# Window attention: V bias moved from a PSUM matmul to a Pool addition after mixing, and the transposed row maximum moved into the V/inverse PSUM bank, with the step order and waits rearranged to match

A Trainium2 kernel in raw Bass, reviewed for correctness before it was run.

## The reference

~~~python
import numpy as np
import jax
import jax.numpy as jnp
def _softmax(x, axis=-1):
    return jax.nn.softmax(x, axis=axis)
def _gelu(x):
    return jax.nn.gelu(x, approximate=True)
def _silu(x):
    return jax.nn.silu(x)
def _sigmoid(x):
    return jax.nn.sigmoid(x)
def _layernorm(x, axis=-1, eps=1e-05):
    m = jnp.mean(x, axis=axis, keepdims=True)
    v = jnp.var(x, axis=axis, keepdims=True)
    return (x - m) / jnp.sqrt(v + eps)
def _scatter_add(tgt, idx, src, axis=0):
    return tgt.at[idx].add(src)
def _segment_sum(src, seg, n):
    return jax.ops.segment_sum(src, seg, n)
kernel_name = 'mk_conv_preact_d1_conv_nchw256_r2_e9e849'
def setup_inputs(seed: int=0):
    np.random.seed(seed)
    _w = jnp.asarray
    def _rec_inputs():
        import jax
        import jax.numpy as jnp
        _gk = jax.random.key(seed)
        x = -8.268e-05 + 0.9999 * jax.random.normal(jax.random.fold_in(_gk, 1), (4, 128, 112, 112), jnp.float32)
        return x
    x = _rec_inputs()
    def _L0_conv_setup():
        import jax, jax.numpy as jnp
        import numpy as np
        WS = 7
        HEADS = 8
        SHIFT = WS // 2
        key = jax.random.key(seed)
        k1, k2, k3 = jax.random.split(key, 3)
        B, C, H, W = (4, 128, 112, 112)
        x = jax.random.normal(k1, (B, C, H, W), dtype=jnp.float32)
        w_qkv = jax.random.normal(k2, (3 * C, C), dtype=jnp.float32) * (1.0 / np.sqrt(C))
        b_qkv = jax.random.normal(k3, (3 * C,), dtype=jnp.float32) * 0.02
        return {'x': x, 'w_qkv': w_qkv, 'b_qkv': b_qkv}
    _L0_conv_all = _L0_conv_setup()
    _L0_conv_in = {k: v for k, v in _L0_conv_all.items() if k in ('w_qkv', 'b_qkv')}
    del _L0_conv_all
    return {'x': x, 'L0_conv_w_qkv': _L0_conv_in['w_qkv'], 'L0_conv_b_qkv': _L0_conv_in['b_qkv']}
def reference(x, L0_conv_w_qkv, L0_conv_b_qkv):
    import jax
    import jax.numpy as jnp
    def _L0_conv_ref(x, w_qkv, b_qkv):
        import jax, jax.numpy as jnp
        import numpy as np
        WS = 7
        HEADS = 8
        SHIFT = WS // 2
        B, C, H, W = x.shape
        hd = C // HEADS
        Hn, Wn = (H // WS, W // WS)
        xs = jnp.roll(x, (-SHIFT, -SHIFT), axis=(-2, -1))
        qkv = jnp.einsum('bchw,oc->bohw', xs, w_qkv) + b_qkv[None, :, None, None]
        w = qkv.reshape(B, 3, HEADS, hd, Hn, WS, Wn, WS)
        w = jnp.transpose(w, (1, 0, 4, 6, 2, 5, 7, 3))
        w = w.reshape(3, B, Hn, Wn, HEADS, WS * WS, hd)
        q, k, v = (w[0], w[1], w[2])
        scale = 1.0 / np.sqrt(hd)
        scores = jnp.einsum('bxyhqd,bxyhkd->bxyhqk', q, k) * scale
        attn = jax.nn.softmax(scores, axis=-1)
        out = jnp.einsum('bxyhqk,bxyhkd->bxyhqd', attn, v)
        out = out.reshape(B, Hn, Wn, HEADS, WS, WS, hd)
        out = jnp.transpose(out, (0, 3, 6, 1, 4, 2, 5))
        out = out.reshape(B, C, H, W)
        out = jnp.roll(out, (SHIFT, SHIFT), axis=(-2, -1))
        return out
    def _gn(v, G=32, eps=1e-05):
        B_, C_, H_, W_ = v.shape
        g = v.reshape(B_, G, C_ // G, H_, W_)
        m = jnp.mean(g, axis=(2, 3, 4), keepdims=True)
        s = jnp.var(g, axis=(2, 3, 4), keepdims=True)
        return ((g - m) / jnp.sqrt(s + eps)).reshape(v.shape)
    def _ln_c(v, eps=1e-06):
        m = jnp.mean(v, axis=1, keepdims=True)
        s = jnp.var(v, axis=1, keepdims=True)
        return (v - m) / jnp.sqrt(s + eps)
    def _ln_t(v, eps=1e-05):
        m = jnp.mean(v, axis=-1, keepdims=True)
        s = jnp.var(v, axis=-1, keepdims=True)
        return (v - m) / jnp.sqrt(s + eps)
    def _to_tokens(v):
        B_, C_, H_, W_ = v.shape
        return v.reshape(B_, C_, H_ * W_).transpose(0, 2, 1)
    def _from_tokens(t, like):
        B_, C_, H_, W_ = like.shape
        return t.transpose(0, 2, 1).reshape(B_, C_, H_, W_)
    x = x + _L0_conv_ref(_gn(x), L0_conv_w_qkv, L0_conv_b_qkv)
    return x
_drawn_inputs = setup_inputs
def setup_inputs(seed=0):
    import zlib
    import numpy as np
    out = dict(_drawn_inputs(seed))
    spreads = {}
    factors = {}
    for name, (base, spread) in spreads.items():
        noise = np.random.default_rng([zlib.crc32(name.encode()), seed]).standard_normal(out[name].shape)
        drawn = base * np.exp(spread * noise) if base else spread * noise
        out[name] = jnp.asarray(drawn.astype(out[name].dtype))
    for name, factor in factors.items():
        out[name] = (out[name] * factor).astype(out[name].dtype)
    return out
~~~

## The kernel before

This version passed the check below.

Parts that the change does not touch are left out, as marked.

~~~python
import numpy as np
import concourse.bass as bass
from concourse import mybir
from contextlib import ExitStack
B, C, H, W = 4, 128, 112, 112
WS, SHIFT, HEADS, GN_GROUPS = 7, 3, 8, 32
HD = C // HEADS
PER = C // GN_GROUPS
EPS = 1e-5
TOK = WS * WS
BANDS = H // WS
NW = W // WS
GW = NW // 2
GT = GW * TOK
HP = HEADS // 2
PC = 2 * HD
QP = TOK + 1
ROWS2 = 2 * QP
PITCH = 64
PAIRS = GW // 2
BAND = WS * W
SLOTS = 2 * BANDS
GROUPS = B * BANDS * 2
STAT = 448
CHUNKS = H * W // STAT
Q_LEN = GW * ROWS2
Q_PAD = 128 - ROWS2
PIECES = 7
NEWTON = 3
X_SCALE, W_SCALE = 2.0, 64.0
R_SCALE = 64.0
def window_attention(nc, x, w_qkv, b_qkv, out):
    f32, f16, bf16, i32 = mybir.dt.float32, mybir.dt.float16, mybir.dt.bfloat16, mybir.dt.int32
    ALU, ACT, AX = mybir.AluOpType, mybir.ActivationFunctionType, mybir.AxisListType
# ... lines 35 to 37 left out
    with ctx:
        def sb(name, shape, dt=f32):
            return ctx.enter_context(nc.sbuf_tensor(name, shape, dt))
        def sem(name):
            return ctx.enter_context(nc.semaphore(name))
# ... lines 43 to 58 left out
        mixed = sb("mixed", [C, 2, GW, TOK])
        stage = sb("stage", [C, 2 * BAND])
        w_nat = sb("w_nat", [C, 3, C])
        w_t = sb("w_t", [C, 3, C])
        w_hi, w_lo = sb("w_hi", [C, 3, C], f16), sb("w_lo", [C, 3, C], f16)
        bias = sb("bias", [C, 3])
        bias_line = sb("bias_line", [PC + 1, C])
        bias_rows = sb("bias_rows", [C, C], f16)
        ones_rows = sb("ones_rows", [C, 2, PITCH], f16)
        ident = sb("ident", [C, C])
        ident16 = sb("ident16", [C, ROWS2], bf16)
        even_odd = sb("even_odd", [C, 2])
        window_of = sb("window_of", [C, GW])
        slot_of = sb("slot_of", [C, GW])
        row_side = sb("row_side", [C, 2])
# ... lines 74 to 91 left out
        half_bits = sb("half_bits", [C, 8], i32)
        agg = sb("agg", [C, 2])
        mean_c, rstd_c = sb("mean_c", [C, 32]), sb("rstd_c", [C, 32])
        shift_c = sb("shift_c", [C, 1])
        psum = ctx.enter_context(nc.psum_tensor("psum", [128, 8, 512], f32))
        ROW_BANKS, COL_BANKS, OUT_BANKS = slice(0, 2), (slice(6, 8), slice(2, 4)), slice(6, 8)
        NEG_BANK, SUM_BANK, QK_BANK, V_BANK, INV_BANK = 0, 3, 4, 5, 5
        PLACE = [w // 2 + PAIRS * (w % 2) for w in range(GW)]
        SPARE_SUM = slice(PAIRS * ROWS2, PAIRS * ROWS2 + TOK)
        SPARE = slice(PAIRS * ROWS2, (PAIRS + 1) * ROWS2)
        loaded0 = [sem(f"loaded_first_{n}") for n in range(PIECES)]
        loaded = [None] + [sem(f"loaded_image_{b}") for b in range(1, B)]
        w_loaded, stored = sem("w_loaded"), sem("stored")
        consts, sized, fitted = sem("consts"), sem("sized"), sem("fitted")
        line_loaded, line_ready = sem("line_loaded"), sem("line_ready")
        ident_made, copies_made, picks_found, picks_made = (sem(n) for n in ("ident_made", "copies_made", "picks_found", "picks_made"))
        w_transposed, w_scaled, w_split, scales_ready = (sem(n) for n in ("w_transposed", "w_scaled", "w_split", "scales_ready"))
        pool_chain, dve_chain, agg_chain = sem("pool_chain"), sem("dve_chain"), sem("agg_chain")
        stats_done, norm_ready = sem("stats_done"), sem("norm_ready")
        waited, waited_sp, waited_pe = sem("waited"), sem("waited_sp"), sem("waited_pe")
        xn_ready, x_high, x_split = sem("xn_ready"), sem("x_high"), sem("x_split")
        k_mm, q_mm, v_mm = sem("k_mm"), sem("q_mm"), sem("v_mm")
# ... lines 114 to 122 left out
        even_done, join_done, mixed_done, add_done = (sem(n) for n in ("even_done", "join_done", "mixed_done", "add_done"))
        def wait(engine, semaphore, count):
            if not isinstance(count, int) or count > 0:
                engine.wait_ge(semaphore, count)
        def in_windows(flat, first, n):
            rows = flat.rearrange("p (r c) -> p r c", c=W)[:, :, first:first + n * WS]
            return rows.rearrange("p r (w c) -> p w r c", c=WS)
        def pieces(half):
            if half == 0:
                return [(0, GW, 0, WS, SHIFT)]
# ... lines 133 to 145 left out
        def _(sp):
            sp.dma_start(w_nat[:, :, :], w_qkv.rearrange("(j o) c -> o j c", j=3)).then_inc(w_loaded, 16)
            sp.dma_start(bias[:, :], b_qkv.rearrange("(j o) -> o j", j=3), allow_slow_non_contiguous=True).then_inc(w_loaded, 16)
            def load_rows(b, row, n, semaphore, slot_row):
                sp.dma_start(image[:, slot_row * W:(slot_row + n) * W],
                             x_v[b, :, row * W:(row + n) * W]).then_inc(semaphore, 16)
            rows = H // PIECES
            for n in range(PIECES - 1):
                load_rows(0, n * rows + SHIFT, rows, loaded0[n], n * rows)
            load_rows(0, H - rows + SHIFT, rows - SHIFT, loaded0[PIECES - 1], H - rows)
            load_rows(0, 0, SHIFT, loaded0[PIECES - 1], H - SHIFT)
            for row in (0, PC):
                sp.dma_start(bias_line[row:row + 1, :], b_qkv[2 * C:3 * C].rearrange("(o c) -> o c", o=1)).then_inc(line_loaded, 16)
            load_rows(1, SHIFT, H - SHIFT, loaded[1], H)
            load_rows(1, 0, SHIFT, loaded[1], 2 * H - SHIFT)
            def store_band(b, y):
                t = b * BANDS + y
                sp.wait_ge(add_done, 2 * t + 2)
                sp.sem_inc(waited_sp, 1)
                at = (y & 1) * BAND
                top = (WS - SHIFT) * W
# ... lines 167 to 171 left out
            def load_band(b_static, y):
                at = (b_static % 2) * BANDS * BAND + y * BAND
                top = (WS - SHIFT) * W
                slot = image[:, bass.ds(at, BAND)]
                sp.dma_start(slot[:, 0:top], x_v[b_static, :, bass.ds((y * WS + SHIFT) * W, top)]).then_inc(loaded[b_static], 16)
                sp.dma_start(slot[:, top:BAND], x_v[b_static, :, bass.ds(((y + 1) & (BANDS - 1)) * BAND, BAND - top)]
                             ).then_inc(loaded[b_static], 16)
            def wait_stored(b, y):
                sp.wait_ge(stored, 32 * (b * BANDS + y) + 32)
                sp.sem_inc(waited_sp, 1)
            for b in range(2):
                with sp.Fori(0, BANDS) as y:
                    store_band(b, y)
                    load_band(b + 2, y)
                    sp.wait_ge(loaded[b + 2], 32 * y + 32)
                    wait_stored(b, y)
            with sp.Fori(2, B) as b:
# ... lines 189 to 194 left out
        def _(pool):
            nc.gpsimd.memset(ident[:, :], 0.0).then_inc(pool_chain, 1)
            pool.wait_ge(pool_chain, 1)
            nc.gpsimd.affine_select(out=ident[:, :], in_=ident[:, :], compare_op=ALU.not_equal, fill=1.0, base=0,
                                    pattern=[[-1, C]], channel_multiplier=1).then_inc(ident_made, 1)
            pool.wait_ge(sized, 1)
            nc.gpsimd.partition_all_reduce(size_all[:, :], size[:, :], C, bass.bass_isa.ReduceOp.max).then_inc(sized, 1)
            nc.gpsimd.memset(same_head[:, :, :], 0.0).then_inc(consts, 1)
            pool.wait_ge(consts, 1)
            for c in range(HP):
                for e in range(2):
                    at = c * PC + e * HD
                    nc.gpsimd.memset(same_head[c * PC:(c + 1) * PC, e, at:at + HD], 1.0).then_inc(consts, 1)
                pool.wait_ge(consts, 2 * c + 3)
            nc.gpsimd.memset(k_hi[:, :, :, TOK:PITCH], 0.0).then_inc(consts, 1)
            nc.gpsimd.memset(k_lo[:, :, :, TOK:PITCH], 0.0).then_inc(consts, 1)
            nc.gpsimd.memset(q_halves[:, :, :, TOK:QP], 0.0).then_inc(consts, 1)
            nc.gpsimd.memset(q_masks[:, :, 2 * Q_LEN:], 0.0).then_inc(consts, 1)
            nc.gpsimd.memset(neg_halves[:, :, :], 0.0).then_inc(consts, 1)
            nc.gpsimd.memset(sum_rows[:, :, :, :, :, :], 0.0).then_inc(consts, 1)
            nc.gpsimd.memset(bias_rows[:, :], 0.0).then_inc(consts, 1)
            nc.gpsimd.memset(ones_rows[:, :, :], 0.0).then_inc(consts, 1)
            pool.wait_ge(consts, 17)
            for a in range(PAIRS):
                for e in range(2):
                    nc.gpsimd.memset(sum_rows[0:TOK, a, e, :, 2 * a, e], 1.0 / R_SCALE).then_inc(consts, 1)
            nc.gpsimd.memset(ones_rows[0:1, :, 0:TOK], 1.0).then_inc(consts, 1)
            pool.wait_ge(consts, 26)
            nc.gpsimd.memset(ones_rows[PC:PC + 1, :, 0:TOK], 1.0).then_inc(consts, 1)
            pool.wait_ge(consts, 27)
            for a in range(PAIRS):
                for e in range(2):
                    nc.gpsimd.memset(sum_rows[PITCH:PITCH + TOK, a, e, :, 2 * a + 1, e], 1.0 / R_SCALE).then_inc(consts, 1)
            pool.wait_ge(consts, 35)
            pool.wait_ge(w_scaled, 6)
            nc.gpsimd.tensor_tensor(w_lo[:, :, :], w_t[:, :, :], w_hi[:, :, :], ALU.subtract).then_inc(w_split, 1)
            def split_x(g, par):
                pool.wait_ge(xn_ready, g + 1)
                wait(pool, v_mm, g - 1)
                pool.sem_inc(waited, 1)
                nc.gpsimd.tensor_scalar(xn_hi[:, par, :, 0:TOK], xn[:, :, :], 1.0, 0.0, ALU.mult, ALU.add).then_inc(x_high, 1)
                pool.wait_ge(x_high, g + 1)
                nc.gpsimd.tensor_tensor(xn_lo[:, par, :, 0:TOK], xn[:, :, :], xn_hi[:, par, :, 0:TOK],
                                        ALU.subtract).then_inc(x_split, 1)
            def split_k(g, par):
                pool.wait_ge(k_evac, g + 1)
                wait(pool, col_mm, g - 1)
                pool.sem_inc(waited, 1)
                k = k32[:, :].rearrange("p (w k) -> p w k", k=TOK)
                nc.gpsimd.tensor_scalar(k_hi[:, par, :, 0:TOK], k, 1.0, 0.0, ALU.mult, ALU.add).then_inc(k_high, 1)
                pool.wait_ge(k_high, g + 1)
                nc.gpsimd.tensor_tensor(k_lo[:, par, :, 0:TOK], k, k_hi[:, par, :, 0:TOK], ALU.subtract).then_inc(k_split, 1)
            def split_max(g, par):
                pool.wait_ge(max_done[0], g + 1)
                pool.wait_ge(max_done[1], g + 1)
                wait(pool, neg_mm, g)
                pool.sem_inc(waited, 1)
                nc.gpsimd.tensor_scalar(neg_halves[:, :, 0:GW], neg_max[:, par, :, :], 1.0, 0.0, ALU.mult,
                                        ALU.add).then_inc(neg_high, 1)
                pool.wait_ge(neg_high, g + 1)
                nc.gpsimd.tensor_tensor(neg_halves[:, :, GW:2 * GW], neg_max[:, par, :, :], neg_halves[:, :, 0:GW],
                                        ALU.subtract).then_inc(neg_split, 1)
            def add_image(g, t, half):
                pool.wait_ge(mixed_done, g + 2)
                if half == 0:
                    wait(pool, stored, 32 * (t - 1))
                pool.sem_inc(waited, 1)
                at, st = (t & (SLOTS - 1)) * BAND, (t & 1) * BAND
                for piece in pieces(half):
                    last = nc.gpsimd.tensor_tensor(pixel_view(stage[:, bass.ds(st, BAND)], piece),
                                                   token_view(mixed[:, half, :, :], piece),
                                                   pixel_view(image[:, bass.ds(at, BAND)], piece), ALU.add)
                last.then_inc(add_done, 1)
            def step(g, n, par):
                if live(g - 1):
                    split_max(g - 1, 1 - par)
                if live(g):
                    split_k(g, par)
                if live(g - 3):
                    add_image(g - 3, n - 2 + par, 1 - par)
                if live(g + 2):
# ... lines 276 to 284 left out
        def _(act):
            act.wait_ge(ident_made, 1)
            nc.scalar.copy(ident16[:, :], ident[:, 0:ROWS2]).then_inc(copies_made, 1)
            act.wait_ge(picks_found, 1)
            nc.scalar.copy(pick_window[:, :, 0:TOK], window_of[:, :, None].broadcast_to([C, GW, TOK])).then_inc(picks_made, 1)
            act.wait_ge(fitted, 1)
            act.wait_ge(w_transposed, 1)
            for w in (w_hi, w_t):
                for n in range(3):
                    nc.scalar.activation(w[:, n, :], psum[:, QK_BANK, n * C:(n + 1) * C], ACT.Identity,
                                         scale=fit[:, n:n + 1]).then_inc(w_scaled, 1)
            act.wait_ge(picks_found, 2)
            for w in range(GW):
                nc.scalar.activation(pick_head[:, w, :], own_head[:, :], ACT.Identity,
                                     scale=slot_of[:, w:w + 1]).then_inc(picks_made, 1)
            def normalise(g, t, half):
                wait(act, x_split, g)
                at = (t & (SLOTS - 1)) * BAND
                for piece in pieces(half):
                    last = nc.scalar.activation(token_view(xn, piece), pixel_view(image[:, bass.ds(at, BAND)], piece),
                                                ACT.Identity, bias=shift_c[:, 0:1], scale=rstd_c[:, 0:1])
                last.then_inc(xn_ready, 1)
            def evac_k(g):
                act.wait_ge(k_mm, g + 1)
                wait(act, k_split, g)
                nc.scalar.activation(k32[:, :], psum[:, QK_BANK, 0:GT], ACT.Identity, bias=k_bias[:, 0:1]).then_inc(k_evac, 1)
            def evac_q(g):
                act.wait_ge(q_mm, g + 1)
                wait(act, q_masked, g)
                nc.scalar.activation(q_halves[:, 0, :, 0:TOK], psum[:, QK_BANK, 0:GT].rearrange("p (w q) -> p w q", q=TOK),
                                     ACT.Identity, bias=q_bias[:, 0:1]).then_inc(q_high, 1)
            def evac_neg(g):
                act.wait_ge(neg_mm, g + 1)
                wait(act, col_mm, g)
                nc.scalar.copy(neg_rows[:, :], psum[:, NEG_BANK, SPARE]).then_inc(neg_ready, 1)
            def exp(g, u):
                act.wait_ge(col_mm, g + 1)
                wait(act, out_mm, g)
                nc.scalar.activation(probs_t[:, 2 * u:2 * u + 2, :, :].rearrange("p h a q -> p h (a q)"),
                                     psum[:, COL_BANKS[u], 0:PAIRS * ROWS2], ACT.Exp, scale=exp_scale[:, 0:1]).then_inc(exp_done[u], 1)
            def evac_v(g, par):
                act.wait_ge(v_mm, g + 1)
                wait(act, out_mm, g - 1)
                nc.scalar.copy(v_rows[:, par, :, :].rearrange("p a d -> p (a d)"), psum[:, V_BANK, :]).then_inc(v_evac, 1)
            def high_inverse(g):
                act.wait_ge(inv_done, g + 1)
                wait(act, inv_split, g)
                nc.scalar.copy(inv_hi[:, :], inv32[:, :]).then_inc(inv_high, 1)
            def evac_even(g):
                act.wait_ge(out_mm, g + 1)
                wait(act, join_done, g + 1)
                even = psum[:, OUT_BANKS, :].rearrange("p s (a q) -> p s a q", a=PAIRS)[:, :, :, 0:TOK]
                nc.scalar.activation(even_out[:, :, :, :], even, ACT.Identity, scale=v_scale[:, 0:1]).then_inc(even_done, 1)
            def step(g, n, par):
                if live(g):
                    evac_k(g)
                if live(g + 2):
                    normalise(g + 2, n + 1, par)
                if live(g - 2):
                    high_inverse(g - 2)
                if live(g - 1):
                    evac_neg(g - 1)
                if live(g - 2):
                    evac_even(g - 2)
                if live(g):
                    evac_v(g, par)
                if live(g + 1):
                    evac_q(g + 1)
                if live(g - 1):
                    exp(g - 1, 0)
                    exp(g - 1, 1)
            act.wait_ge(norm_ready, 1)
            step(-2, -1, 0)
            act.wait_ge(scales_ready, 1)
            for g in range(-1, 4):
                step(g, g // 2, g & 1)
# ... lines 361 to 363 left out
            for b in range(1, B):
                act.wait_ge(norm_ready, b + 1)
                with act.Fori(b * BANDS - 1, (b + 1) * BANDS - 1) as n:
                    step(2 * n, n, 0)
# ... lines 368 to 371 left out
        def _(dve):
            chained = [0]
            def chain(instruction):
                chained[0] += 1
                instruction.then_inc(dve_chain, 1)
# ... lines 377 to 393 left out
            chain(nc.vector.tensor_reduce(work_b[:, 0:GW], ident[:, :].rearrange("p (h t w) -> p t w h", t=4, w=GW)[:, 1], AX.X,
                                          ALU.add))
            nc.vector.tensor_tensor(window_of[:, :], window_of[:, :], work_b[:, 0:GW], ALU.add).then_inc(picks_found, 1)
            slots = ident[:, :].rearrange("p (c t w e) -> p t w c e", c=HP, t=2, e=2)
            chain(nc.vector.tensor_reduce(work_a[:, 0:GW], slots[:, 1], AX.XY, ALU.add))
# ... lines 399 to 402 left out
            def pick_heads():
                dve.wait_ge(consts, 9)
                chain(nc.vector.tensor_scalar(own_head[:, :], same_head[:, 0, :], row_side[:, 0:1], None, ALU.mult))
                nc.vector.scalar_tensor_tensor(own_head[:, :], same_head[:, 1, :], row_side[:, 1:2], own_head[:, :], ALU.mult,
                                               ALU.add).then_inc(picks_found, 1)
            def fit_weights():
                dve.wait_ge(sized, 2)
                chain(nc.vector.tensor_scalar(size_all[:, :], size_all[:, :], 1e-12, 1.0 / W_SCALE, ALU.max, ALU.mult))
                nc.vector.reciprocal(fit[:, :], size_all[:, :]).then_inc(fitted, 1)
            def work_out_scales():
                dve.wait_ge(fitted, 1)
                nc.vector.tensor_scalar(q_bias[:, :], bias[:, 0:1], fit[:, 0:1], X_SCALE, ALU.mult, ALU.mult)
                nc.vector.tensor_scalar(k_bias[:, :], bias[:, 1:2], fit[:, 1:2], X_SCALE, ALU.mult, ALU.mult)
                nc.vector.tensor_scalar(v_scale[:, :], even_odd[:, :], size_all[:, 2:3], 1.0 / (X_SCALE * R_SCALE), ALU.mult, ALU.mult)
                chain(nc.vector.tensor_scalar(low_rows[:, :], low_rows[:, :], -1.0, None, ALU.mult))
                chain(nc.vector.tensor_scalar(exp_scale[:, :], size_all[:, 0:1], size_all[:, 1:2], None, ALU.mult))
                nc.vector.tensor_scalar(exp_scale[:, :], exp_scale[:, :], float(HD) ** -0.5 / X_SCALE ** 2, None,
                                        ALU.mult).then_inc(scales_ready, 1)
                dve.wait_ge(line_loaded, 32)
                dve.wait_ge(consts, 35)
                for row in (slice(0, 1), slice(PC, PC + 1)):
                    chain(nc.vector.tensor_scalar(bias_line[row, :], bias_line[row, :], fit[row, 2:3], X_SCALE, ALU.mult, ALU.mult))
                    last = nc.vector.tensor_copy(bias_rows[row, :], bias_line[row, :])
                chain(last)
                row = slice(PC, PC + 1)
                nc.vector.tensor_tensor(bias_rows[row, :], bias_line[row, :], bias_rows[row, :], ALU.subtract).then_inc(line_ready, 1)
            def take_stats(at, chunk):
                nc.vector.bn_stats(stats[:, bass.ds(chunk, 1), :].rearrange("p o s -> p (o s)"),
                                   image[:, bass.ds(at, STAT)]).then_inc(stats_done, 1)
            linked = [0]
            def link(instruction):
                linked[0] += 1
# ... lines 435 to 472 left out
            def low_q(g):
                dve.wait_ge(q_high, g + 1)
                nc.vector.scalar_tensor_tensor(q_halves[:, 1, :, 0:TOK], psum[:, QK_BANK, 0:GT].rearrange("p (w q) -> p w q", q=TOK),
                                               q_bias[:, 0:1], q_halves[:, 0, :, 0:TOK], ALU.add, ALU.subtract).then_inc(q_low, 1)
            def mask_q(g, par):
                dve.wait_ge(q_low, g + 1)
                wait(dve, col_mm, g - 1)
                both = q_masks[:, par, 0:2 * Q_LEN].rearrange("p (n e q) -> p n e q", e=2, q=QP)
                for e in range(2):
                    last = nc.vector.tensor_scalar(both[:, :, e, :], q_halves[:, :, :, :].rearrange("p l w q -> p (l w) q"),
                                                   even_odd[:, e:e + 1], None, ALU.mult)
                last.then_inc(q_masked, 1)
            def maximum(g, par, j):
                dve.wait_ge(row_mm[j], g + 1)
                wait(dve, neg_split, g - 1)
                nc.vector.tensor_reduce(neg_max[:, par, 2 * j:2 * j + 2, :], psum[0:ROWS2, ROW_BANKS, 0:GT]
                                        .rearrange("p h (w k) -> p h w k", k=TOK), AX.X, ALU.max, negate=True).then_inc(max_done[j], 1)
            def invert(g):
                dve.wait_ge(sum_mm, g + 1)
                nc.vector.reciprocal(inv32[:, :], psum[:, SUM_BANK, SPARE_SUM]).then_inc(inv_done, 1)
            def low_inverse(g):
                dve.wait_ge(inv_high, g + 1)
                wait(dve, inv_mm, g)
                nc.vector.scalar_tensor_tensor(inv_rows[:, :], inv_hi[:, :], low_rows[:, 0:1], inv32[:, :],
                                               ALU.mult, ALU.add).then_inc(inv_split, 1)
            def join(g):
                dve.wait_ge(even_done, g + 1)
                wait(dve, mixed_done, g + 1)
                odd = psum[:, OUT_BANKS, :].rearrange("p s (a q) -> p (s a) q", a=PAIRS)[:, :, QP:QP + TOK]
                last = nc.vector.scalar_tensor_tensor(summed[:, :, :], odd, v_scale[:, 1:2], even_out[:, :, :, :].rearrange("p s a q -> p (s a) q"),
                                                      ALU.mult, ALU.add)
                last.then_inc(join_done, 1)
            def scale_rows(g, par):
                dve.wait_ge(inv_mm, g + 1)
                dve.wait_ge(join_done, g + 2)
                wait(dve, add_done, g - 1)
                nc.vector.tensor_tensor(mixed[:, par, :, :].rearrange("p (a s) q -> p s a q", s=2),
                                        psum[:, INV_BANK, 0:GT].rearrange("p (s a q) -> p s a q", s=2, q=TOK),
                                        summed[:, :, :].rearrange("p (s a) q -> p s a q", s=2), ALU.mult).then_inc(mixed_done, 1)
            def step(g, n, par, chunks=(), image_at=None, first=None, before=None, after=None):
                if first:
                    first()
                if live(g):
                    mask_q(g, par)
                if live(g - 2):
                    invert(g - 2)
                    low_inverse(g - 2)
                for chunk in chunks:
                    take_stats(image_at + chunk * STAT, chunk)
                if live(g - 2):
                    join(g - 2)
                if before:
                    before()
                if live(g):
                    maximum(g, par, 0)
# ... lines 528 to 533 left out
                if live(g):
                    maximum(g, par, 1)
            def two_steps(n, chunk=None, image_at=None):
                step(2 * n, n, 0, () if chunk is None else (chunk,), image_at)
                step(2 * n + 1, n, 1, () if chunk is None else (chunk + 1,), image_at)
# ... lines 539 to 544 left out
            for n in range(PIECES):
                if n == PIECES // 2:
                    pick_heads()
                if n == PIECES - 2:
                    fit_weights()
                dve.wait_ge(loaded0[n], 16 if n < PIECES - 1 else 32)
                for chunk in range(n * CHUNKS // PIECES, (n + 1) * CHUNKS // PIECES):
                    take_stats(chunk * STAT, chunk)
# ... lines 553 to 566 left out
            for b in (1, 2):
# ... lines 568 to 570 left out
                for n in range(4):
                    dve.wait_ge(loaded[b + 1], 32 * -(-(2 * n + 2) * STAT // BAND))
                    two_steps(first + n, 2 * n, at)
                dve.wait_ge(loaded[b + 1], 32 * BANDS)
# ... lines 575 to 582 left out
        def _(pe):
            pe.wait_ge(w_loaded, 32)
            pe.wait_ge(ident_made, 1)
            for j in range(3):
                last = nc.tensor.transpose(psum[:, QK_BANK, j * C:(j + 1) * C], w_nat[:, j, :], ident[:, :])
            last.then_inc(w_transposed, 1)
            pe.wait_ge(w_scaled, 6)
            pe.wait_ge(w_split, 1)
            pe.wait_ge(consts, 35)
            pe.wait_ge(copies_made, 1)
            pe.wait_ge(picks_made, GW + 1)
            products = ((w_hi, xn_hi), (w_hi, xn_lo), (w_lo, xn_hi))
            def project_k(g, par):
                pe.wait_ge(q_low, g + 1)
                for n, (w, xs) in enumerate(products):
                    last = nc.tensor.matmul(psum[:, QK_BANK, 0:GT], w[:, 1, :], xs[:, par, :, 0:TOK], start=n == 0, stop=n == 2)
                last.then_inc(k_mm, 1)
            def project_q(g, par):
                pe.wait_ge(x_split, g + 1)
                wait(pe, k_evac, g)
                for n, (w, xs) in enumerate(products):
                    last = nc.tensor.matmul(psum[:, QK_BANK, 0:GT], w[:, 0, :], xs[:, par, :, 0:TOK], start=n == 0, stop=n == 2)
                last.then_inc(q_mm, 1)
            def project_v(g, par):
                if isinstance(g, int) and g == 0:
                    pe.wait_ge(line_ready, 1)
                wait(pe, v_evac, g)
                wait(pe, mixed_done, g - 1)
                nc.tensor.matmul(psum[:, V_BANK, :].rearrange("p (a d) -> p a d", a=PAIRS), ones_rows[:, :, :].rearrange("p s k -> p (s k)"),
                                 bias_rows[:, None, :].broadcast_to([C, PAIRS, C]), start=True, stop=False, skip_group_check=True)
                for a in range(PAIRS):
                    for n, (wv, xs) in enumerate(products):
                        last = nc.tensor.matmul(psum[:, V_BANK, a * C:(a + 1) * C],
                                                xs[:, par, 2 * a:2 * a + 2, :].rearrange("p w k -> p (w k)"),
                                                wv[:, 2, :], start=False, stop=n == 2, skip_group_check=True)
                last.then_inc(v_mm, 1)
            def row_scores(g, par, j):
                if j == 0:
                    pe.wait_ge(q_masked, g + 1)
                    pe.wait_ge(k_split, g + 1)
                    wait(pe, neg_ready, g)
                wait(pe, max_done[1 - j], g + j)
                for w in range(GW):
                    for n, (low, k) in enumerate(((0, k_hi), (0, k_lo), (Q_LEN, k_hi))):
                        for h in (2 * j, 2 * j + 1):
                            rows = slice(h * PC, (h + 1) * PC)
                            last = nc.tensor.matmul(psum[:, ROW_BANKS.start + h - 2 * j, w * TOK:(w + 1) * TOK],
                                                    q_masks[rows, par, low + w * ROWS2:low + w * ROWS2 + 128], k[rows, par, w, 0:TOK],
                                                    start=n == 0, stop=n == 2, skip_group_check=True)
                last.then_inc(row_mm[j], 1)
            def turn_max(g):
                pe.wait_ge(neg_split, g + 1)
                nc.tensor.matmul(psum[:, NEG_BANK, SPARE], neg_halves[:, :, :].rearrange("p h r -> p (h r)"), ident16[0:ROWS2, :],
                                 start=True, stop=True, skip_group_check=True).then_inc(neg_mm, 1)
            def column_scores(g, par):
                wait(pe, exp_done[1], g)
                wait(pe, inv_done, g)
                wait(pe, join_done, g + 1)
                for a in range(PAIRS):
                    for n, (k, low) in enumerate(((k_hi, 0), (k_lo, 0), (k_hi, Q_LEN))):
                        for s in range(2):
                            w, side = 2 * a + s, slice(PITCH * s, PITCH * (s + 1))
                            for h in range(HP):
                                rows = slice(h * PC, (h + 1) * PC)
                                nc.tensor.matmul(psum[side, COL_BANKS[h // 2].start + h % 2, a * ROWS2:(a + 1) * ROWS2], k[rows, par, w, :],
                                                 q_masks[rows, par, low + w * ROWS2:low + (w + 1) * ROWS2],
                                                 start=a == 0 and n == 0, stop=False, skip_group_check=True)
                pe.wait_ge(neg_ready, g + 1)
                for a in range(PAIRS):
                    for h in range(HP):
                        rows = slice(h * PC, (h + 1) * PC)
                        last = nc.tensor.matmul(psum[:, COL_BANKS[h // 2].start + h % 2, a * ROWS2:(a + 1) * ROWS2],
                                                pick_window[rows, 2 * a:2 * a + 2, :].rearrange("p w k -> p (w k)"),
                                                neg_rows[rows, :], start=False, stop=True, skip_group_check=True)
                last.then_inc(col_mm, 1)
            def sum_keys(g):
                pe.wait_ge(exp_done[0], g + 1)
                pe.wait_ge(exp_done[1], g + 1)
                for a in range(PAIRS):
                    for e in range(2):
                        for c in range(HP):
                            last = nc.tensor.matmul(psum[c * PC:(c + 1) * PC, SUM_BANK, SPARE_SUM],
                                                    sum_rows[:, a, e, :, :, :].rearrange("p t w s -> p (t w s)"),
                                                    probs_t[:, c, a, e * QP:e * QP + TOK],
                                                    start=a + e == 0, stop=a + e == PAIRS, skip_group_check=True)
                last.then_inc(sum_mm, 1)
            def weigh(g, par):
                pe.wait_ge(v_evac, g + 1)
                wait(pe, join_done, g + 1)
                pe.sem_inc(waited_pe, 1)
                for a in range(PAIRS):
                    for c in range(HP):
                        for s in range(2):
                            side = slice(PITCH * s, PITCH * (s + 1))
                            last = nc.tensor.matmul(psum[c * PC:(c + 1) * PC, OUT_BANKS.start + s, a * C:a * C + ROWS2],
                                                    v_rows[side, par, a, c * PC:(c + 1) * PC], probs_t[side, c, a, :],
                                                    start=True, stop=True, skip_group_check=True)
                last.then_inc(out_mm, 1)
            def spread_inverse(g, after_v=True):
                pe.wait_ge(inv_split, g + 1)
                if after_v:
                    pe.wait_ge(v_evac, g + 3)
                else:
                    pe.wait_ge(mixed_done, g + 1)
                for w in range(GW):
                    last = nc.tensor.matmul(psum[:, INV_BANK, PLACE[w] * TOK:(PLACE[w] + 1) * TOK], pick_head[:, w, :], inv_rows[:, :],
                                            start=True, stop=True, skip_group_check=True)
                last.then_inc(inv_mm, 1)
            def step(g, par):
                if live(g):
                    project_v(g, par)
                if live(g - 2):
                    sum_keys(g - 2)
                if live(g - 1):
                    turn_max(g - 1)
                if live(g - 2):
                    weigh(g - 2, par)
                if live(g + 1):
                    project_q(g + 1, 1 - par)
                if live(g):
                    row_scores(g, par, 0)
                if live(g - 2):
                    spread_inverse(g - 2, live(g))
                if live(g - 1):
                    column_scores(g - 1, 1 - par)
                if live(g):
                    row_scores(g, par, 1)
                if live(g + 1):
                    project_k(g + 1, 1 - par)
# ... lines 712 to 718 left out
_INS = ["x", "L0_conv_w_qkv", "L0_conv_b_qkv"]
_OUT = (B, C, H, W)
def kernel(**inputs):
# ... lines 722 to 726 left out
    for name in _INS:
        a = _np.ascontiguousarray(inputs[name])
        arrays[f"in_{name}_dram"] = a
        args.append(nc.dram_tensor(f"in_{name}_dram", a.shape, mybir.dt.from_np(a.dtype), kind="ExternalInput").ap())
    args.append(nc.dram_tensor("out_dram", _OUT, mybir.dt.float32, kind="ExternalOutput").ap())
# ... lines 732 to 735 left out
~~~

## The change

Softmax weights sum to one, so the V bias can be added once per output channel after normalisation. That removes the bias line, the ones rows and one full-bank matmul per group. The transposed row maxima leave bank 0 for columns 392:492 of bank 5, so `row_scores` no longer waits for their evacuation. `turn_max`, `evac_neg` and the statistics chunks are moved within the step so that the engines wait less on one another.

~~~diff
--- before.py
+++ after.py
@@ -61,11 +61,8 @@
         w_nat = sb("w_nat", [C, 3, C])
         w_t = sb("w_t", [C, 3, C])
         w_hi, w_lo = sb("w_hi", [C, 3, C], f16), sb("w_lo", [C, 3, C], f16)
         bias = sb("bias", [C, 3])
-        bias_line = sb("bias_line", [PC + 1, C])
-        bias_rows = sb("bias_rows", [C, C], f16)
-        ones_rows = sb("ones_rows", [C, 2, PITCH], f16)
         ident = sb("ident", [C, C])
         ident16 = sb("ident16", [C, ROWS2], bf16)
         even_odd = sb("even_odd", [C, 2])
         window_of = sb("window_of", [C, GW])
@@ -94,17 +91,17 @@
         mean_c, rstd_c = sb("mean_c", [C, 32]), sb("rstd_c", [C, 32])
         shift_c = sb("shift_c", [C, 1])
         psum = ctx.enter_context(nc.psum_tensor("psum", [128, 8, 512], f32))
         ROW_BANKS, COL_BANKS, OUT_BANKS = slice(0, 2), (slice(6, 8), slice(2, 4)), slice(6, 8)
-        NEG_BANK, SUM_BANK, QK_BANK, V_BANK, INV_BANK = 0, 3, 4, 5, 5
+        NEG_BANK, SUM_BANK, QK_BANK, V_BANK, INV_BANK = 5, 3, 4, 5, 5
         PLACE = [w // 2 + PAIRS * (w % 2) for w in range(GW)]
         SPARE_SUM = slice(PAIRS * ROWS2, PAIRS * ROWS2 + TOK)
-        SPARE = slice(PAIRS * ROWS2, (PAIRS + 1) * ROWS2)
+        SPARE = slice(GT, GT + ROWS2)
         loaded0 = [sem(f"loaded_first_{n}") for n in range(PIECES)]
         loaded = [None] + [sem(f"loaded_image_{b}") for b in range(1, B)]
         w_loaded, stored = sem("w_loaded"), sem("stored")
         consts, sized, fitted = sem("consts"), sem("sized"), sem("fitted")
-        line_loaded, line_ready = sem("line_loaded"), sem("line_ready")
+        bias_added = sem("bias_added")
         ident_made, copies_made, picks_found, picks_made = (sem(n) for n in ("ident_made", "copies_made", "picks_found", "picks_made"))
         w_transposed, w_scaled, w_split, scales_ready = (sem(n) for n in ("w_transposed", "w_scaled", "w_split", "scales_ready"))
         pool_chain, dve_chain, agg_chain = sem("pool_chain"), sem("dve_chain"), sem("agg_chain")
         stats_done, norm_ready = sem("stats_done"), sem("norm_ready")
@@ -153,10 +150,8 @@
             for n in range(PIECES - 1):
                 load_rows(0, n * rows + SHIFT, rows, loaded0[n], n * rows)
             load_rows(0, H - rows + SHIFT, rows - SHIFT, loaded0[PIECES - 1], H - rows)
             load_rows(0, 0, SHIFT, loaded0[PIECES - 1], H - SHIFT)
-            for row in (0, PC):
-                sp.dma_start(bias_line[row:row + 1, :], b_qkv[2 * C:3 * C].rearrange("(o c) -> o c", o=1)).then_inc(line_loaded, 16)
             load_rows(1, SHIFT, H - SHIFT, loaded[1], H)
             load_rows(1, 0, SHIFT, loaded[1], 2 * H - SHIFT)
             def store_band(b, y):
                 t = b * BANDS + y
@@ -211,22 +206,16 @@
             nc.gpsimd.memset(q_halves[:, :, :, TOK:QP], 0.0).then_inc(consts, 1)
             nc.gpsimd.memset(q_masks[:, :, 2 * Q_LEN:], 0.0).then_inc(consts, 1)
             nc.gpsimd.memset(neg_halves[:, :, :], 0.0).then_inc(consts, 1)
             nc.gpsimd.memset(sum_rows[:, :, :, :, :, :], 0.0).then_inc(consts, 1)
-            nc.gpsimd.memset(bias_rows[:, :], 0.0).then_inc(consts, 1)
-            nc.gpsimd.memset(ones_rows[:, :, :], 0.0).then_inc(consts, 1)
-            pool.wait_ge(consts, 17)
+            pool.wait_ge(consts, 15)
             for a in range(PAIRS):
                 for e in range(2):
                     nc.gpsimd.memset(sum_rows[0:TOK, a, e, :, 2 * a, e], 1.0 / R_SCALE).then_inc(consts, 1)
-            nc.gpsimd.memset(ones_rows[0:1, :, 0:TOK], 1.0).then_inc(consts, 1)
-            pool.wait_ge(consts, 26)
-            nc.gpsimd.memset(ones_rows[PC:PC + 1, :, 0:TOK], 1.0).then_inc(consts, 1)
-            pool.wait_ge(consts, 27)
             for a in range(PAIRS):
                 for e in range(2):
                     nc.gpsimd.memset(sum_rows[PITCH:PITCH + TOK, a, e, :, 2 * a + 1, e], 1.0 / R_SCALE).then_inc(consts, 1)
-            pool.wait_ge(consts, 35)
+            pool.wait_ge(consts, 31)
             pool.wait_ge(w_scaled, 6)
             nc.gpsimd.tensor_tensor(w_lo[:, :, :], w_t[:, :, :], w_hi[:, :, :], ALU.subtract).then_inc(w_split, 1)
             def split_x(g, par):
                 pool.wait_ge(xn_ready, g + 1)
@@ -253,10 +242,14 @@
                                         ALU.add).then_inc(neg_high, 1)
                 pool.wait_ge(neg_high, g + 1)
                 nc.gpsimd.tensor_tensor(neg_halves[:, :, GW:2 * GW], neg_max[:, par, :, :], neg_halves[:, :, 0:GW],
                                         ALU.subtract).then_inc(neg_split, 1)
+            def add_bias(g, half):
+                pool.wait_ge(mixed_done, g + 2)
+                pool.sem_inc(waited, 1)
+                nc.gpsimd.tensor_scalar(mixed[:, half, :, :], mixed[:, half, :, :], bias[:, 2:3], None, ALU.add).then_inc(bias_added, 1)
             def add_image(g, t, half):
-                pool.wait_ge(mixed_done, g + 2)
+                pool.wait_ge(bias_added, g + 1)
                 if half == 0:
                     wait(pool, stored, 32 * (t - 1))
                 pool.sem_inc(waited, 1)
                 at, st = (t & (SLOTS - 1)) * BAND, (t & 1) * BAND
@@ -265,8 +258,10 @@
                                                    token_view(mixed[:, half, :, :], piece),
                                                    pixel_view(image[:, bass.ds(at, BAND)], piece), ALU.add)
                 last.then_inc(add_done, 1)
             def step(g, n, par):
+                if live(g - 3):
+                    add_bias(g - 3, 1 - par)
                 if live(g - 1):
                     split_max(g - 1, 1 - par)
                 if live(g):
                     split_k(g, par)
@@ -314,8 +309,9 @@
                 nc.scalar.activation(q_halves[:, 0, :, 0:TOK], psum[:, QK_BANK, 0:GT].rearrange("p (w q) -> p w q", q=TOK),
                                      ACT.Identity, bias=q_bias[:, 0:1]).then_inc(q_high, 1)
             def evac_neg(g):
                 act.wait_ge(neg_mm, g + 1)
+                wait(act, inv_mm, g)
                 wait(act, col_mm, g)
                 nc.scalar.copy(neg_rows[:, :], psum[:, NEG_BANK, SPARE]).then_inc(neg_ready, 1)
             def exp(g, u):
                 act.wait_ge(col_mm, g + 1)
@@ -341,16 +337,16 @@
                 if live(g + 2):
                     normalise(g + 2, n + 1, par)
                 if live(g - 2):
                     high_inverse(g - 2)
-                if live(g - 1):
-                    evac_neg(g - 1)
                 if live(g - 2):
                     evac_even(g - 2)
                 if live(g):
                     evac_v(g, par)
                 if live(g + 1):
                     evac_q(g + 1)
+                if live(g - 1):
+                    evac_neg(g - 1)
                 if live(g - 1):
                     exp(g - 1, 0)
                     exp(g - 1, 1)
             act.wait_ge(norm_ready, 1)
@@ -417,16 +413,8 @@
                 chain(nc.vector.tensor_scalar(low_rows[:, :], low_rows[:, :], -1.0, None, ALU.mult))
                 chain(nc.vector.tensor_scalar(exp_scale[:, :], size_all[:, 0:1], size_all[:, 1:2], None, ALU.mult))
                 nc.vector.tensor_scalar(exp_scale[:, :], exp_scale[:, :], float(HD) ** -0.5 / X_SCALE ** 2, None,
                                         ALU.mult).then_inc(scales_ready, 1)
-                dve.wait_ge(line_loaded, 32)
-                dve.wait_ge(consts, 35)
-                for row in (slice(0, 1), slice(PC, PC + 1)):
-                    chain(nc.vector.tensor_scalar(bias_line[row, :], bias_line[row, :], fit[row, 2:3], X_SCALE, ALU.mult, ALU.mult))
-                    last = nc.vector.tensor_copy(bias_rows[row, :], bias_line[row, :])
-                chain(last)
-                row = slice(PC, PC + 1)
-                nc.vector.tensor_tensor(bias_rows[row, :], bias_line[row, :], bias_rows[row, :], ALU.subtract).then_inc(line_ready, 1)
             def take_stats(at, chunk):
                 nc.vector.bn_stats(stats[:, bass.ds(chunk, 1), :].rearrange("p o s -> p (o s)"),
                                    image[:, bass.ds(at, STAT)]).then_inc(stats_done, 1)
             linked = [0]
@@ -503,8 +491,9 @@
                                                       ALU.mult, ALU.add)
                 last.then_inc(join_done, 1)
             def scale_rows(g, par):
                 dve.wait_ge(inv_mm, g + 1)
+                dve.wait_ge(neg_ready, min(g + 2, GROUPS) if isinstance(g, int) else g + 2)
                 dve.wait_ge(join_done, g + 2)
                 wait(dve, add_done, g - 1)
                 nc.vector.tensor_tensor(mixed[:, par, :, :].rearrange("p (a s) q -> p s a q", s=2),
                                         psum[:, INV_BANK, 0:GT].rearrange("p (s a q) -> p s a q", s=2, q=TOK),
@@ -513,13 +502,13 @@
                 if first:
                     first()
                 if live(g):
                     mask_q(g, par)
+                for chunk in chunks:
+                    take_stats(image_at + chunk * STAT, chunk)
                 if live(g - 2):
                     invert(g - 2)
                     low_inverse(g - 2)
-                for chunk in chunks:
-                    take_stats(image_at + chunk * STAT, chunk)
                 if live(g - 2):
                     join(g - 2)
                 if before:
                     before()
@@ -587,9 +576,9 @@
                 last = nc.tensor.transpose(psum[:, QK_BANK, j * C:(j + 1) * C], w_nat[:, j, :], ident[:, :])
             last.then_inc(w_transposed, 1)
             pe.wait_ge(w_scaled, 6)
             pe.wait_ge(w_split, 1)
-            pe.wait_ge(consts, 35)
+            pe.wait_ge(consts, 31)
             pe.wait_ge(copies_made, 1)
             pe.wait_ge(picks_made, GW + 1)
             products = ((w_hi, xn_hi), (w_hi, xn_lo), (w_lo, xn_hi))
             def project_k(g, par):
@@ -603,25 +592,21 @@
                 for n, (w, xs) in enumerate(products):
                     last = nc.tensor.matmul(psum[:, QK_BANK, 0:GT], w[:, 0, :], xs[:, par, :, 0:TOK], start=n == 0, stop=n == 2)
                 last.then_inc(q_mm, 1)
             def project_v(g, par):
-                if isinstance(g, int) and g == 0:
-                    pe.wait_ge(line_ready, 1)
                 wait(pe, v_evac, g)
                 wait(pe, mixed_done, g - 1)
-                nc.tensor.matmul(psum[:, V_BANK, :].rearrange("p (a d) -> p a d", a=PAIRS), ones_rows[:, :, :].rearrange("p s k -> p (s k)"),
-                                 bias_rows[:, None, :].broadcast_to([C, PAIRS, C]), start=True, stop=False, skip_group_check=True)
+                wait(pe, neg_ready, g - 1)
                 for a in range(PAIRS):
                     for n, (wv, xs) in enumerate(products):
                         last = nc.tensor.matmul(psum[:, V_BANK, a * C:(a + 1) * C],
                                                 xs[:, par, 2 * a:2 * a + 2, :].rearrange("p w k -> p (w k)"),
-                                                wv[:, 2, :], start=False, stop=n == 2, skip_group_check=True)
+                                                wv[:, 2, :], start=n == 0, stop=n == 2, skip_group_check=True)
                 last.then_inc(v_mm, 1)
             def row_scores(g, par, j):
                 if j == 0:
                     pe.wait_ge(q_masked, g + 1)
                     pe.wait_ge(k_split, g + 1)
-                    wait(pe, neg_ready, g)
                 wait(pe, max_done[1 - j], g + j)
                 for w in range(GW):
                     for n, (low, k) in enumerate(((0, k_hi), (0, k_lo), (Q_LEN, k_hi))):
                         for h in (2 * j, 2 * j + 1):
@@ -629,10 +614,15 @@
                             last = nc.tensor.matmul(psum[:, ROW_BANKS.start + h - 2 * j, w * TOK:(w + 1) * TOK],
                                                     q_masks[rows, par, low + w * ROWS2:low + w * ROWS2 + 128], k[rows, par, w, 0:TOK],
                                                     start=n == 0, stop=n == 2, skip_group_check=True)
                 last.then_inc(row_mm[j], 1)
-            def turn_max(g):
+            def turn_max(g, after_v=True):
+                if after_v:
+                    pe.wait_ge(v_evac, g + 2)
+                else:
+                    pe.wait_ge(mixed_done, g)
                 pe.wait_ge(neg_split, g + 1)
+                pe.sem_inc(waited_pe, 1)
                 nc.tensor.matmul(psum[:, NEG_BANK, SPARE], neg_halves[:, :, :].rearrange("p h r -> p (h r)"), ident16[0:ROWS2, :],
                                  start=True, stop=True, skip_group_check=True).then_inc(neg_mm, 1)
             def column_scores(g, par):
                 wait(pe, exp_done[1], g)
@@ -677,13 +667,12 @@
                             last = nc.tensor.matmul(psum[c * PC:(c + 1) * PC, OUT_BANKS.start + s, a * C:a * C + ROWS2],
                                                     v_rows[side, par, a, c * PC:(c + 1) * PC], probs_t[side, c, a, :],
                                                     start=True, stop=True, skip_group_check=True)
                 last.then_inc(out_mm, 1)
-            def spread_inverse(g, after_v=True):
+            def spread_inverse(g):
                 pe.wait_ge(inv_split, g + 1)
-                if after_v:
-                    pe.wait_ge(v_evac, g + 3)
-                else:
+                if isinstance(g, int) and g == GROUPS - 1:
+                    pe.wait_ge(neg_ready, g + 1)
                     pe.wait_ge(mixed_done, g + 1)
                 for w in range(GW):
                     last = nc.tensor.matmul(psum[:, INV_BANK, PLACE[w] * TOK:(PLACE[w] + 1) * TOK], pick_head[:, w, :], inv_rows[:, :],
                                             start=True, stop=True, skip_group_check=True)
@@ -692,18 +681,18 @@
                 if live(g):
                     project_v(g, par)
                 if live(g - 2):
                     sum_keys(g - 2)
-                if live(g - 1):
-                    turn_max(g - 1)
                 if live(g - 2):
                     weigh(g - 2, par)
                 if live(g + 1):
                     project_q(g + 1, 1 - par)
                 if live(g):
                     row_scores(g, par, 0)
+                if live(g - 1):
+                    turn_max(g - 1, live(g))
                 if live(g - 2):
-                    spread_inverse(g - 2, live(g))
+                    spread_inverse(g - 2)
                 if live(g - 1):
                     column_scores(g - 1, 1 - par)
                 if live(g):
                     row_scores(g, par, 1)
~~~

## The check

The check is the build for the chip, then a run in the instruction-level simulator with its race detector on. The run must end, and the outputs must be finite and agree with the reference within bounds. The ways it can end:

A. it passes
B. a data race: two accesses to the same memory (SBUF, PSUM or DRAM) that nothing orders, a PSUM bank conflict among them
C. a semaphore race: a wait that different increments can meet, or an increment or clear that is not ordered with a wait and can change what the wait sees
D. deadlock or hang: instructions wait on each other for ever, whether the build finds the cycle, the simulator stops, or the run times out
E. NaN or inf turns up in an output or on the way
F. wrong values: finite, but they differ from the reference by more than the check allows
G. a read of memory that was never written or still holds another tile's data, or an access out of bounds
H. the build refuses the kernel: no space, an operand or instruction that the hardware rules do not allow, or a check of the builder such as low-precision accumulation
I. the chip stops the program with an error

## The review, before the run

**Bank 5 (riskiest).** It now holds V (0:512), INV (0:392) and NEG (`SPARE = slice(GT, GT + ROWS2)`, 392:492). NEG and INV columns are disjoint and fit in 512. In PE step g the order is `project_v(g)`, `turn_max(g-1)`, `spread_inverse(g-2)`.
- `project_v(g)` waits `v_evac >= g`, `mixed_done >= g-1` and `neg_ready >= g-1`. `mixed_done` appears to start at one, since Pool waits `g + 2` for group g. These waits therefore cover V(g-1), INV(g-3) and NEG(g-2), all previous readers.
- `turn_max(g-1)` waits `v_evac >= g+1`, so V(g) has been read. `spread_inverse(g-2)` follows it in PE order, so dropping its own `v_evac` wait is sound.
- ACT `evac_neg(g-1)` waits `neg_mm >= g` and `inv_mm >= g-1`. PE has finished both writes before ACT reads.
- DVE `scale_rows(g-2)` waits `neg_ready >= g`, so ACT and DVE never read the bank together.

**Start flags.** `start=n == 0` per pair in `project_v` clears the written-bits of the whole bank, but not data. Each pair's three products finish before the next pair starts. `spread_inverse` clears NEG's bits, but NEG is only read afterwards. `row_scores` already used this pattern.

**Ends of the run (GROUPS = 128).**
- Step 1: `evac_neg(0)` skips its `inv_mm` wait, and no INV write exists yet.
- Step 128: `turn_max(127, False)` waits `mixed_done >= 127`, meaning `scale_rows(125)`. That waited `neg_ready >= 127`, so NEG(126) is also free. `scale_rows(126)` waits for 128, which `evac_neg(127)` supplies.
- Step 129: `spread_inverse(127)` waits `neg_ready >= 128` and `mixed_done >= 128`. `scale_rows(127)` is capped by `min(g + 2, GROUPS)`. All are reachable.

**Deadlock.**
- `scale_rows(g-2)` needs `evac_neg(g-1)`, which follows `evac_q(g+1)` on ACT. That needs `project_q(g+1)` and `mask_q(g)`, both early in step g.
- `turn_max(g-1)` needs `split_max(g-1)`, whose last input is DVE's final maximum of step g-1.
- `add_bias(g-3)`, now first on Pool, needs `scale_rows(g-3)`. DVE must issue that before the maximum which `split_max(g-1)` awaits anyway.
- No cycle appears. `take_stats` contains no wait, so moving it is harmless.

**Removed waits.**
- DVE lost `wait_ge(consts, 35)`, yet `mask_q` reads the pad of `q_halves` that Pool clears. The order survives: Pool's `consts`, PE's `wait_ge(consts, 31)`, `q_mm`, `q_high`, then `low_q` and `mask_q`.
- `row_scores` lost `neg_ready`. Banks 0 and 1 now hold only scores, and `max_done` guards them.
- The operands of `row_scores` are still guarded by `q_masked` and `k_split`.

**Constants.** The count is 1 + 8 + 6 = 15, then 8 + 8 gives 31, matching all visible waits. The two `sum_rows` loops now run with no wait between them, but write partitions 0:49 and 64:113. Both follow the zero fill through `wait_ge(consts, 15)`.

**Bias.** `bias[:, 2:3]` is loaded under `w_loaded`. Pool is ordered behind it through PE, `w_transposed`, ACT and `w_scaled`. Output partitions are V channels, and `v_scale` with `R_SCALE` brings `mixed` to true units, so the raw bias is right.

`add_image` waits `bias_added >= g+1`. `scale_rows(g)` waits for `add_done` of g-2 before overwriting that half of `mixed`. Padding tokens of V previously received zero from `ones_rows`, so omitting that matmul leaves them unchanged.

**Other hazards.** `neg_rows` is protected by `col_mm`, `neg_halves` by `neg_mm`, and `inv_rows` by `inv_mm`. The in-place Pool operation is fp32 with a per-partition scalar. SBUF use falls.

Least trust: the three-way sharing of bank 5, together with the omitted loop tails, which must call the last steps with plain integers. The previous version's own tail tests on `live(g)` required the same.

Chances: A 82%, B 6%, C 2%, D 4%, E 1%, F 2%, G 1%, H 2%, I 0%.

Forecast: A

## The result

The version passed the check. It also gave the right result on a Trainium2 chip.

## Which parts matter

Each of these was run through the same check:

- the change without its part at lines 633 to 705 (from `def turn_max(g):`) of the kernel before: failed with a data race ("PsumBankConflict: PSUM bank conflict (core 0): PE WRITE(psum) and the earlier Activation READ(psum) both use PSUM bank 5, partitions 0-31, and nothing orders them: the earlier instruction is Activation instruction #30 and engine PE is only synchronized with Activation instructions through #25. Two engines may not access one 2048-byte PSUM bank within the same 32-partition quadrant at the same time, reads included and whether or not their bytes overlap (here partitions 0-127 on Activation and 0-127 on PE): the bank is one single-ported RAM per partition a")

## Why

The change puts three tenants in PSUM bank 5: V in columns 0:512, the inverse in 0:392 and the turned maximum in 392:492 (`SPARE = slice(GT, GT + ROWS2)`). PE writes all three. ACT reads V and the maximum, and DVE reads the inverse. Disjoint columns do not help: the Trainium skill's "PSUM — Partial Sum Buffer" says two engines on one bank and quadrant at the same time collide whatever bytes they touch.

**`turn_max(g-1)` against `evac_v(g)`.** `project_v(g)` fills the bank earlier in the same PE step, and ACT reads all of it. The order comes from `pe.wait_ge(v_evac, g + 2)`, which for group g-1 asks for V(g) to have been read. The run without the part from `def turn_max(g):` to the PE step decides this place. It kept bank 5 but lost the wait and the new order, and it failed with "PE WRITE(psum) and the earlier Activation READ(psum) both use PSUM bank 5".

In that variant `project_v` still waits on `v_evac` and `neg_ready`, and the old `spread_inverse` waits on `v_evac` or, at the tail, on `mixed_done`. `turn_max` is then the bank 5 writer with nothing ordering it after the V read. Besides the conflict, its write would replace 100 of the 128 V columns of the last pair (384:512) whenever it came first. The message's instruction #30 is not tied to a trip here, because the piece list for half 1 is left out.

**Position of `turn_max`.** The wait alone in the old place would be a cycle (not run). The old PE order was `project_v(g)`, `sum_keys(g-2)`, `turn_max(g-1)`, `weigh(g-2)`. On ACT, `evac_even(g-2)` precedes `evac_v(g)` and waits for `weigh(g-2)`. So `turn_max` would wait for `evac_v`, which stands behind a wait for a matmul that stands behind `turn_max`. The new order puts `weigh` first. On ACT, `evac_neg(g-1)` likewise had to move behind `evac_v(g)`: ahead of it, it would wait for a `turn_max` that waits for `evac_v(g)`.

**`evac_neg(g-1)` against `spread_inverse(g-2)`.** PE writes the inverse after the maximum without waiting for `neg_ready`. The added `wait(act, inv_mm, g)` makes ACT wait for inverse g-2. Without it, ACT could read the bank during the inverse matmuls (not run).

**`scale_rows(g-2)` against `evac_neg(g-1)`.** `dve.wait_ge(neg_ready, ...)` asks for count g, so DVE reads after ACT. `project_v(g+1)` then waits for `neg_ready >= g` and `mixed_done >= g`. Since `mixed_done` is g + 2 once `scale_rows(g)` is done, this covers both readers.

**Tail, 128 groups.** At step 128 there is no V matmul, and `turn_max(127, False)` waits for `mixed_done >= 127`. That is `scale_rows(125)`, which had waited for `neg_ready >= 127`. The cap `min(g + 2, GROUPS)` keeps `scale_rows(127)` from asking for a 129th maximum. `spread_inverse(127)` waits for both last readers.

**Counts and numerics.** `consts` gives 1 + 8 + 6 = 15, then 16 more, which matches 31. Numerator and denominator use the same `probs_t`, so the weights sum to one up to rounding and the V bias can be added afterwards. `v_scale` and the inverse undo `X_SCALE`, `W_SCALE` and `R_SCALE`, so the raw `bias[:, 2:3]` is in the right units. A scaled bias would have given wrong values (not run). `add_image` now waits for `bias_added`, so it reads the sum.

The evidence does not settle which single line of the left-out part was enough, nor what each of the other added waits prevents. Those rest on reading the code.

## On a chip

The result states that this version was also right on a Trainium2 chip, but timings not met in that run stay open. The Trainium skill's "PSUM — Partial Sum Buffer" describes a collision as two engines in one bank and partition in the same cycle, so a chip run alone could miss an unordered pair; the race detector's pass is the stronger evidence for ordering.

## The review in hindsight

The forecast was right. The step that decided it was "`turn_max(g-1)` waits `v_evac >= g+1`, so V(g) has been read", and the run with that part left out failed on bank 5, between PE and ACT, as the reasoning implies. The reader-by-reader treatment of the bank and the count at steps 128 and 129 were also sound.

One real gap is in the deadlock paragraph. It lists only `split_max(g-1)` as what `turn_max(g-1)` needs, and leaves out the newly added wait for `evac_v(g)`. That edge runs through ACT's queue to `evac_even(g-2)` and on to `weigh(g-2)`, so with this ACT order it needs `turn_max` to stand after `weigh` in the PE step, and `evac_neg(g-1)` to stand after `evac_v(g)` on ACT. "No cycle appears" was therefore true but not shown for the riskiest new edge. The ACT and PE `step` bodies, read side by side, close it.

## What to carry to other kernels

When a tile moves into a PSUM bank that other engines read, list every writer and reader of the bank and find a wait for each cross-engine pair, even where the columns are disjoint; the run with the PE part left out failed on a cross-engine pair (there the columns, 392:492 and 0:512, do overlap), and its message says that overlap of the bytes does not matter. Then follow each new wait through the other engine's program order, since a wait that removes a race can close a cycle if its instruction stays in its old place. Count the last trips separately, where a producer that used to carry the ordering no longer runs.
